# A change to a kernel

A Trainium2 kernel in raw Bass. Each change is traced through the code before it is run; then its result is given, and at the end why.

## The inputs

From the reference program:

~~~python
kernel_name = 'mk_decoder_preln_d4_seqx_r8_a1d446'
~~~

The reference program's inputs, by name, type and shape:

~~~text
x: float32 [8, 256, 128]
ctx_1024: float32 [8, 256, 128]
mask_BxS_ik0: int32 [8, 256]
mask_Bx1xSxS2_ff0: float32 [8, 1, 256, 256]
L0_attn_wq: float32 [128, 128]
L0_attn_wk: float32 [128, 128]
L0_attn_wv: float32 [128, 128]
L0_attn_wo: float32 [128, 128]
L0_attn_norm1_w: float32 [128]
L0_attn_norm2_w: float32 [128]
L0_attn_w1: float32 [512, 128]
L0_attn_w2: float32 [128, 512]
L0_attn_w3: float32 [512, 128]
L0_xattn_Wq: float32 [128, 128]
L0_xattn_bq: float32 [128]
L0_xattn_Wk: float32 [128, 128]
L0_xattn_bk: float32 [128]
L0_xattn_Wv: float32 [128, 128]
L0_xattn_bv: float32 [128]
L0_xattn_Wo: float32 [128, 128]
L0_xattn_bo: float32 [128]
L0_ffn_router_w: float32 [8, 128]
L0_ffn_router_b: float32 [8]
L0_ffn_temperature: float32 [1]
L0_ffn_wg: float32 [8, 128, 256]
L0_ffn_wp: float32 [8, 128, 256]
L0_ffn_wo: float32 [8, 256, 128]
L1_attn_qkv_w: float32 [384, 128]
L1_attn_qkv_b: float32 [384]
L1_attn_proj_w: float32 [128, 128]
L1_attn_proj_b: float32 [128]
L1_xattn_wq: float32 [128, 128]
L1_xattn_wk: float32 [128, 128]
L1_xattn_wv: float32 [128, 128]
L1_xattn_wo: float32 [128, 128]
L1_xattn_bq: float32 [128]
L1_xattn_bk: float32 [128]
L1_xattn_bv: float32 [128]
L1_xattn_bo: float32 [128]
L1_ffn_w_gate: float32 [512, 128]
L1_ffn_w_up: float32 [512, 128]
L1_ffn_w_down: float32 [128, 512]
L2_attn_Wqkv: float32 [384, 128]
L2_attn_bqkv: float32 [384]
L2_attn_gq: float32 [128]
L2_attn_gk: float32 [128]
L2_attn_Wout: float32 [128, 128]
L2_attn_bout: float32 [128]
L2_attn_gout: float32 [128]
L2_xattn_Wq: float32 [128, 1024]
L2_xattn_bq: float32 [1024]
L2_xattn_Wk: float32 [128, 1024]
L2_xattn_bk: float32 [1024]
L2_xattn_Wv: float32 [128, 1024]
L2_xattn_bv: float32 [1024]
L2_xattn_Wo: float32 [1024, 128]
L2_xattn_bo: float32 [128]
L2_ffn_gate_w: float32 [128, 8]
L2_ffn_gate_b: float32 [8]
L2_ffn_w1: float32 [8, 128, 256]
L2_ffn_b1: float32 [8, 256]
L2_ffn_w2: float32 [8, 128, 256]
L2_ffn_b2: float32 [8, 256]
L2_ffn_wg: float32 [8, 256, 256]
L2_ffn_bg: float32 [8, 256]
L2_ffn_w3: float32 [8, 256, 128]
L2_ffn_b3: float32 [8, 128]
L3_attn_qkv_w: float32 [384, 128]
L3_attn_proj_w: float32 [128, 128]
L3_attn_proj_b: float32 [128]
L3_xattn_Wq: float32 [128, 128]
L3_xattn_bq: float32 [128]
L3_xattn_Wk: float32 [128, 128]
L3_xattn_bk: float32 [128]
L3_xattn_Wv: float32 [128, 128]
L3_xattn_bv: float32 [128]
L3_xattn_Wo: float32 [128, 128]
L3_xattn_bo: float32 [128]
L3_ffn_w1: float32 [512, 128]
L3_ffn_b1: float32 [512]
L3_ffn_w2: float32 [128, 512]
L3_ffn_b2: float32 [128]
~~~

## The kernel

This version passes the check below. Parts that the changes do not touch are left out, as marked.

~~~python
import itertools
from contextlib import ExitStack, contextmanager
import numpy as np
import concourse.bass as bass
from concourse import mybir
P = 128
SEQS, SEQ, D = 8, 256, 128
TILES = SEQS * SEQ // P
PT = 4
PAIR = PT * P
PAIRS = TILES // PT
HEADS, HD = 16, 8
GROUPS = 4
Q_PARTS, K_PARTS = (0, 0, 1, 1, 0, 2), (0, 1, 0, 1, 2, 0)
# ... lines 15 to 26 left out
class Link:
    def __init__(self, eng, sem):
        self.eng, self.sem, self.n = eng, sem, 0
    def tick(self, ins):
        self.n += 1
        ins.then_inc(self.sem, 1)
        return self.n
    def upto(self, n):
        self.eng.wait_ge(self.sem, n)
    def settle(self):
        self.eng.wait_ge(self.sem, self.n)
# ... lines 38 to 40 left out
class Core:
    def __init__(self, nc, ctx, layout, ks):
        self.nc, self.layout, self.ks = nc, layout, ks
        sb = lambda name, shape, dt=F32: ctx.enter_context(nc.sbuf_tensor(name, shape, dt))
        self.x = sb("x", [P, TILES * D])
        self.ctxT = sb("ctxT", [P, TILES * P])
# ... lines 47 to 51 left out
        self.mv = sb("mv", [P, TILES, 2])
        self.rstd = sb("rstd", [P, TILES])
# ... lines 54 to 63 stand in the diff
        names = [f"{n}_{b}" for n in ("w_loaded", "x_loaded") for b in range(BUFS)] + ["y_stored_0", "y_stored_1"]
        names += [f"row_{t}" for t in range(TILES)]
        self.routed = {n: ctx.enter_context(nc.semaphore(n)) for n in names}
# ... lines 67 to 70 left out
        self.sems, self.ctx = {}, ctx
        self.ident = self.c("ident")
    def c(self, name):
        o, n = self.layout["const"][name]
        return self.const[:, o:o + n]
    def psb(self, bank):
        return self.ps[:, bank, 0:256].bitcast(BF16)
    def sem(self, name):
        if name not in self.sems:
            self.sems[name] = self.held.enter_context(self.nc.semaphore(name))
        return self.sems[name]
# ... lines 82 to 105 left out
def load_weights(C, eng, k, packed):
    w = C.layout[SUBLAYERS[k]]["_width"]
    h = w // 2
    for a, b in ((0, h), (h, w)):
        eng.dma_start(C.region(k)[:, a:b], packed[SUBLAYERS[k]][:, a:b]).then_inc(C.weights_loaded[k], 16)
def start_sublayer(C, k, ks, packed, setup=None):
# ... lines 112 to 140 left out
    moments(v, L, C, [C.xt(i, t) for t in range(PT)])
# ... lines 142 to 159 left out
def centre_pair(v, C, m, xn, ready):
    for t in range(PT):
        n = m * PT + t
        v.tensor_scalar(xn[:, t, :], C.x[:, n * D:(n + 1) * D], C.mv[:, n, 0:1], C.rstd[:, n:n + 1],
                        ALU.subtract, ALU.mult).then_inc(ready, 1)
# ... lines 165 to 184 left out
class Place:
    def __init__(self, tau, window, jobs):
        self.tau, self.jobs = tau, jobs
        self.n, self.t = divmod(tau, window)
    def job(self, t, ahead):
        m = self.n + ahead
        return m if self.t == t and 0 <= m < self.jobs else None
def attend8(C, k, ks, packed, *, cross, rope=False, causal=False, boundary=None, inner=None):
    nc, w, ps, S = C.nc, C.weights(k), C.ps, C.sem
    kk, V, maxs = C.keys, C.values, C.maxs
    GP, WINDOW = HEADS // 2, HEADS
    SLOTS = PAIRS * WINDOW
# ... lines 197 to 203 stand in the diff
        xn = sb("xn", [P, TILES if rope else PT, D])
        hn = sb("hn", [P, PT, D]) if rope else xn
        hT = sb("hT", [P, PAIR])
# ... lines 207 to 213 stand in the diff
        sums = sb("sums", [P, 2, 2, 4])
        att = sb("att", [P, 2 * PT, D])
# ... lines 216 to 226 left out
            idx = sb("idx", [P, PAIR])
        half = [slice(64 * j, 64 * j + 64) for j in range(2)]
# ... lines 229 to 243 stand in the diff
                at = ks.index(k)
                if at + 1 < len(ks):
                    load_weights(C, sp, ks[at + 1], packed)
                if boundary is not None:
# ... lines 248 to 255 stand in the diff
                def beside_maximum(p):
                    if 0 < p.tau <= SLOTS:
                        g.wait_ge(S("maxs_ready"), p.tau)
                def rotate(m, n):
# ... lines 260 to 286 stand in the diff
                for p in places:
                    for stage, t, ahead, n in stages:
                        m = p.job(t, ahead)
# ... lines 290 to 292 left out
                    if boundary is not None:
                        for b in range(2):
                            for kt in range(2):
                                m = p.job(4 + 2 * b + kt, 1)
                                if m is not None:
                                    if b == kt == 0:
                                        g.wait_ge(S("ranks_ready"), 2 * (m + 1))
                                        if m >= 2:
                                            g.wait_ge(S("p_ready"), WINDOW * (m - 1))
# ... lines 302 to 312 left out
                    else:
                        m = p.job(10, -1)
                        if m is not None:
                            g.wait_ge(S("added"), m + 1)
# ... lines 317 to 320 left out
            def _(v):
# ... lines 322 to 350 left out
                def prepare(m):
# ... lines 352 to 356 left out
                    one = mv[:, m % 2, :, :]
# ... lines 358 to 360 left out
                    first, second, shift = (rstd[:, m % 2, n, :] for n in range(3))
# ... lines 362 to 385 left out
                def add_max(s):
                    m, b, gp = slot(s)
                    v.wait_ge(S("maxT_ready"), s + 1)
                    qh = qs[:, m % 2, gp, b * SEQ:(b + 1) * SEQ]
                    v.tensor_tensor(qh, qh, C.psb(BANK_T)[:, 0:SEQ], ALU.add).then_inc(S("max_in_q"), 1)
                def turned(n, col):
                    return ps[:, BANK_T, SEQ:2 * SEQ].rearrange("p (t j e) -> p t j e", t=2, e=32)[:, :, :, col]
                def invert(g):
                    v.wait_ge(S("pv_turned"), g + 1)
                    return L.tick(v.reciprocal(sums[:, g % 2, :, :], turned(g, HD)))
                def normalise(g, inverted):
                    m, b, h0 = g // (2 * GROUPS), g // GROUPS % 2, (g % GROUPS) * 4 * HD
                    if m >= 2:
                        v.wait_ge(S("attT_ps"), m - 1)
                    t0 = m % 2 * PT + 2 * b
                    dst = att[:, t0:t0 + 2, h0:h0 + 4 * HD].rearrange("p t (j d) -> p t j d", d=HD)
# ... lines 402 to 416 stand in the diff
                        maximum(s)
# ... lines 418 to 430 left out
                    if 0 <= s < SLOTS:
                        v.wait_ge(S("m_used"), s + 1)
# ... lines 433 to 446 stand in the diff
                        if m is not None:
# ... lines 448 to 450 left out
                            bv = w("bv").rearrange("p (h d) -> p h d", d=HD)
                            v.tensor_tensor(V[:, m % 2 * PT:(m % 2 + 1) * PT, :, 0:HD],
                                            ps[:, BANK_B, :].rearrange("p (t h d) -> p t h d", t=PT, d=HD),
                                            bcast(bv, 1, [P, PT, HEADS, HD]), ALU.add).then_inc(S("v_ready"), 1)
                    m = p.job(9, -1)
                    if m is not None:
                        v.wait_ge(S("out_ready"), m + 1)
                        if inner is not None:
                            v.tensor_tensor(inner[:, m * PAIR:(m + 1) * PAIR],
                                            xn[:, m * PT:(m + 1) * PT, :].rearrange("p t d -> p (t d)"),
                                            ps[:, BANK_B, :], ALU.add).then_inc(S("added"), 1)
                        else:
                            v.wait_ge(S("bo_added"), m + 1)
                            v.tensor_tensor(xp(m), xp(m), ps[:, BANK_B, :], ALU.add).then_inc(S("added"), 1)
                    if p.t in ((3,) if rope else (3, 12)):
                        for _ in side:
                            pass
                v.wait_ge(S("added"), PAIRS)
# ... lines 469 to 474 stand in the diff
                    if s >= RING:
                        a.wait_ge(S("pv_ready"), (s - RING) // 2 + 1)
                    if causal:
                        a.activation(probs[:, s % RING, :, 0, :], ps[:, BANK_P:BANK_P + 2, 0:SEQ], ACT.Exp,
                                     scale=HD ** -0.5)
                        a.activation(probs[:, s % RING, :, 1, P:SEQ], ps[:, BANK_P:BANK_P + 2, SEQ + P:2 * SEQ],
                                     ACT.Exp, scale=HD ** -0.5).then_inc(S("probs_ready"), 1)
# ... lines 482 to 485 left out
                def centre(m):
                    a.wait_ge(S("rstd_ready"), m + 1)
                    for t in range(PT):
                        ins = a.activation(xn[:, (m * PT if rope else 0) + t, :],
                                           C.x[:, m * PAIR + t * D:m * PAIR + (t + 1) * D], ACT.Identity,
                                           bias=rstd[:, m % 2, 2, t:t + 1], scale=rstd[:, m % 2, 0, t:t + 1])
# ... lines 492 to 500 left out
                for p in places:
# ... lines 502 to 505 left out
                    if not odd and 0 <= g < SLOTS // 2:
# ... lines 507 to 509 left out
                        a.activation(pv[:, g % 2, :], ps[:, BANK_V, 0:SEQ], ACT.Copy).then_inc(S("pv_copied"), 1)
                    for gp in range(GP):
                        t = Q_LAY + gp + 1
                        m = p.job(t % WINDOW, 1 - t // WINDOW)
                        if m is not None:
# ... lines 515 to 532 stand in the diff
                                a.wait_ge(S("pv_ready"), 2 * GROUPS * (m - 1))
                            a.activation(V[:, m % 2 * PT:(m % 2 + 1) * PT, :, 0:HD],
# ... lines 535 to 541 stand in the diff
                            centre(m)
                        m = p.job(6, 1)
                        if m is not None:
                            a.wait_ge(S("xnT_ps"), m + 1)
                            a.activation(hT[:, :], ps[:, BANK_A, :], ACT.Copy).then_inc(S("hT_ready"), 1)
                        for n, t, ahead, bank, bias in ((0, 8, 1, BANK_A, "bq"), (1, 11, 2, BANK_B, "bk")):
                            m = p.job(t, ahead)
                            if m is not None:
# ... lines 550 to 576 stand in the diff
                        pe.wait_ge(S("m_used"), s)
                    if causal:
                        for qt in range(2):
                            for j in range(2):
                                c = qt * SEQ + qt * P
                                pe.matmul(ps[:, BANK_M + j, c:c + P], maskT[:, 0, :], C.identb[:, :],
# ... lines 583 to 604 left out
                def prob_scores(s):
                    m, b, gp = slot(s)
# ... lines 607 to 647 left out
                def turn_values(s, g):
# ... lines 649 to 652 left out
                    pe.wait_ge(S("pv_copied"), g + 1)
                    for t in range(2):
# ... lines 655 to 668 stand in the diff
                                           w("wv"), start=True, stop=True)
# ... lines 670 to 693 stand in the diff
                            pe.wait_ge(S("hT_ready"), m + 1)
                            yield project(m, BANK_A, "wq", hT[:, :], "q_proj")
                        m = p.job(10, 2)
                        if m is not None:
                            if m:
                                pe.wait_ge(S("v_ready"), m)
                            if m >= 3:
                                pe.wait_ge(S("added"), m - 2)
                            yield project(m, BANK_B, "wk", kvT(m), "k_proj")
# ... lines 703 to 709 stand in the diff
                        yield mm.then_inc(S("attT_ps"), 1)
                    m = p.job(8, -1)
                    if m is not None:
                        pe.wait_ge(S("attT_ready"), m + 1)
                        for t in range(PT):
                            mm = pe.matmul(ps[:, BANK_B, t * P:(t + 1) * P], attT[:, t * P:(t + 1) * P], w("wo"),
                                           start=True, stop=True)
                        yield mm.then_inc(S("out_ready"), 1)
                    for gp in range(GP):
                        t = Q_LAY + gp
                        m = p.job(t % WINDOW, 1 - t // WINDOW)
                        if m is not None:
                            if gp == 0:
                                pe.wait_ge(S("q_parts"), m + 1)
                                pe.wait_ge(S("v_ready"), m + 1)
                                if m >= 2:
                                    pe.wait_ge(S("added"), m - 1)
                                if not rope:
# ... lines 728 to 744 stand in the diff
                        turn_values(s, g)
                    if 0 <= s - 1 < SLOTS:
# ... lines 747 to 751 left out
                    else:
                        next(side, None)
# ... lines 754 to 759 stand in the diff
def swiglu(C, k, y):
    nc, w, ps = C.nc, C.weights(k), C.ps
    FT = 4
    PHASES, LAG = 6, 3
    with ExitStack() as ctx:
        sb = lambda name, shape, dt=F32: ctx.enter_context(nc.sbuf_tensor(f"swiglu_{name}", shape, dt))
        hn = sb("hn", [P, 2, PT, D])
        hT = sb("hT", [P, 2, PAIR])
# ... lines 768 to 770 left out
        sem = lambda m: lambda name: C.sem(f"{name}_{m}")
        with C.turn() as block:
            @block.vector
            def _(v):
# ... lines 775 to 785 left out
                def pair(m):
# ... lines 787 to 789 left out
                    if m >= 2:
                        v.wait_ge(sem(m - 2)("added"), 1)
# ... lines 792 to 808 left out
                    v.tensor_tensor(xs, xs, ps[:, B + 1, :], ALU.add).then_inc(S("added"), 1)
                weave([pair(m) for m in range(PAIRS)], PHASES, LAG)
                v.wait_ge(sem(PAIRS - 1)("added"), 1)
# ... lines 812 to 817 left out
                        a.wait_ge(sem(m - 2)("added"), 1)
# ... lines 819 to 833 left out
            def _(pe):
                def pair(m):
# ... lines 836 to 839 left out
                        pe.wait_ge(sem(m - 2)("added"), 1)
# ... lines 841 to 846 left out
                    for h in range(2):
                        for f in (2 * h, 2 * h + 1):
                            if f >= 2:
                                pe.wait_ge(S("gated_ready"), f - 1)
                            bank = B + 2 * (f % 2)
# ... lines 852 to 865 left out
def choose_two(v, L, C, g, sel, top, n, tmp):
    m, c, cm = tmp
    first = bcast(C.c("first"), 1, [P, n, 8])
# ... lines 869 to 881 left out
class Sorting:
    def __init__(self, C, name, nth, experts, sb):
        self.C, self.nth, self.experts = C, nth, experts
# ... lines 885 to 889 left out
        self.before = sb("before", [P, P])
# ... lines 891 to 899 left out
        self.slot = sb("slot", [P, G])
# ... lines 901 to 906 left out
        self.table = sb("table", [P, HALVES * SLICES], I32)
        self.wt = sb("wt", [P, BUFS, self.lay["_width"]])
# ... lines 909 to 911 left out
    def part(self, j, name):
# ... lines 913 to 920 left out
    def constants(self, g):
        C, E, ready = self.C, 8, self.C.sem("constants")
        first = C.c("first")
# ... lines 924 to 931 left out
        S, n, ps = self.C.sem, TILES * 8, self.C.ps
# ... lines 933 to 941 left out
        C, S, E, G = self.C, self.C.sem, 8, 2 * TILES
        n, W, ps = TILES * E, HALVES * SLICES, self.C.ps
# ... lines 944 to 986 left out
        C, S = self.C, self.C.sem
# ... lines 988 to 991 left out
        S, G, W, ps = self.C.sem, 2 * TILES, HALVES * SLICES, self.C.ps
# ... lines 993 to 1001 left out
        C, S = self.C, self.C.sem
# ... lines 1003 to 1027 left out
        C, S = self.C, self.C.sem
# ... lines 1029 to 1033 left out
        C, S = self.C, self.C.sem
# ... lines 1035 to 1041 left out
        C, S = self.C, self.C.sem
# ... lines 1043 to 1065 left out
    S = C.sem
    for n in range(TILES):
        pe.wait_ge(S("xn_odd" if n % 2 else "xn_even"), n // 2 + 1)
        mm = pe.transpose(C.ps[:, n // PT, (n % PT) * P:(n % PT + 1) * P], xn[:, n, :], C.ident)
# ... lines 1070 to 1084 left out
        self.C, self.nth = C, nth
    def fetch(self, g, m):
        C = self.C
# ... lines 1088 to 1096 left out
        C = self.C
# ... lines 1098 to 1103 left out
        C = self.C
# ... lines 1105 to 1114 left out
def sinkhorn_moe(C, k, ks, packed):
    nc, w, ps = C.nc, C.weights(k), C.ps
    E, FT, ROUNDS, N = 8, 2, 3, SLICE
    LOGITS, RANKS, TABLE = 7, 6, 5
    with ExitStack() as ctx:
        sb = lambda name, shape, dt=F32: ctx.enter_context(nc.sbuf_tensor(f"moe0_{name}", shape, dt))
        R = Sorting(C, "experts0", C.routings(), packed["experts0"], sb)
        xn = sb("xn", [P, TILES, D])
        shift = sb("shift", [P, TILES])
        hT = sb("hT", [P, 2, PAIR])
# ... lines 1125 to 1296 left out
        C.tail = Return(C, R.nth)
def top2_moe(C, k, ks, packed):
    nc, w, ps = C.nc, C.weights(k), C.ps
    E, FT, N = 8, 2, SLICE
    LOGITS, RANKS, TABLE = 7, 6, 5
    with ExitStack() as ctx:
        sb = lambda name, shape, dt=F32: ctx.enter_context(nc.sbuf_tensor(f"moe2_{name}", shape, dt))
        R = Sorting(C, "experts2", C.routings(), packed["experts2"], sb)
        xn = sb("xn", [P, TILES, D])
        shift = sb("shift", [P, TILES])
        hT = sb("hT", [P, 2, PAIR])
# ... lines 1308 to 1433 left out
        C.tail = Return(C, R.nth)
# ... lines 1435 to 1441 left out
    nc, w, ps = C.nc, C.weights(k), C.ps
# ... lines 1443 to 1445 left out
        sb = lambda name, shape, dt=F32: ctx.enter_context(nc.sbuf_tensor(f"flow_{name}", shape, dt))
        xn = sb("xn", [P, 2, PT, D])
        hT = sb("hT", [P, 2, PAIR])
# ... lines 1449 to 1473 left out
        ones = C.c("ones")
        sem = lambda m: lambda name: C.sem(f"{name}_{m}")
# ... lines 1476 to 1513 left out
                        v.wait_ge(sem(m - 2)("added"), 1)
# ... lines 1515 to 1562 left out
                    v.tensor_tensor(xs, xs, ps[:, B + 2, :], ALU.add).then_inc(S("added"), 1)
                weave([pair(m) for m in range(PAIRS)], PHASES, LAG)
                v.wait_ge(sem(PAIRS - 1)("added"), 1)
# ... lines 1566 to 1575 left out
                        a.wait_ge(sem(m - 2)("added"), 1)
# ... lines 1577 to 1617 left out
                        pe.wait_ge(sem(m - 2)("added"), 1)
# ... lines 1619 to 1675 left out
        mm = pe.transpose(C.ps[:, turn_bank, t * P:(t + 1) * P], att[:, t, :], C.ident)
# ... lines 1677 to 1679 left out
        mm = pe.matmul(C.ps[:, out_bank, t * P:(t + 1) * P], attT[:, t * P:(t + 1) * P], w("proj"),
                       start=True, stop=True)
# ... lines 1682 to 1689 left out
    nc, w, ps = C.nc, C.weights(k), C.ps
# ... lines 1691 to 1694 left out
        sb = lambda name, shape, dt=F32: ctx.enter_context(nc.sbuf_tensor(f"lin_{name}", shape, dt))
        xn = sb("xn", [P, 2, PT, D])
        hT = sb("hT", [P, 2, PAIR])
# ... lines 1698 to 1727 left out
        heads, ones = C.c("heads"), C.c("ones")
        sem = lambda m: lambda name: C.sem(f"{name}_{m}")
# ... lines 1730 to 1741 left out
                        v.wait_ge(sem(m - 2)("added"), 1)
# ... lines 1743 to 1811 left out
                    v.tensor_tensor(xs, xs, o[:, r, :, :].rearrange("p t d -> p (t d)"), ALU.add).then_inc(S("added"), 1)
                weave([pair(m) for m in range(PAIRS)], PHASES, LAG)
                v.wait_ge(sem(PAIRS - 1)("added"), 1)
# ... lines 1815 to 1830 left out
                        g.wait_ge(sem(m - 2)("added"), 1)
# ... lines 1832 to 1843 left out
                        a.wait_ge(sem(m - 2)("added"), 1)
# ... lines 1845 to 1886 left out
                        pe.wait_ge(sem(m - 2)("added"), 1)
# ... lines 1888 to 1940 left out
    nc, w, ps = C.nc, C.weights(k), C.ps
# ... lines 1942 to 1945 left out
        sb = lambda name, shape, dt=F32: ctx.enter_context(nc.sbuf_tensor(f"blocks_{name}", shape, dt))
        xn = sb("xn", [P, 2, PT, D])
        hT = sb("hT", [P, 2, PAIR])
# ... lines 1949 to 1964 left out
        sem = lambda m: lambda name: C.sem(f"{name}_{m}")
# ... lines 1966 to 1998 left out
                        v.wait_ge(sem(m - 2)("added"), 1)
# ... lines 2000 to 2037 left out
                    v.tensor_tensor(xs, xs, ps[:, B0, :], ALU.add).then_inc(S("added"), 1)
                weave([pair(m) for m in range(PAIRS)], PHASES, LAG)
                v.wait_ge(sem(PAIRS - 1)("added"), 1)
# ... lines 2041 to 2046 left out
                        a.wait_ge(sem(m - 2)("added"), 1)
# ... lines 2048 to 2071 left out
                        pe.wait_ge(sem(m - 2)("added"), 1)
# ... lines 2073 to 2123 left out
def bit_ffn(C, k, ks, packed):
    nc, w, ps = C.nc, C.weights(k), C.ps
    F, FT = 4 * D, 4
    PHASES, LAG = 7, 4
    with ExitStack() as ctx:
        sb = lambda name, shape, dt=F32: ctx.enter_context(nc.sbuf_tensor(f"bit_{name}", shape, dt))
# ... lines 2130 to 2133 left out
        wt = sb("wt", [P, 3, F])
# ... lines 2135 to 2151 left out
        sem = lambda m: lambda name: C.sem(f"{name}_{m}")
        bf16 = lambda bank: ps[:, bank, :].bitcast(BF16)
        with C.turn() as block:
# ... lines 2155 to 2175 left out
                        v.wait_ge(sem(m - 2)("added"), 1)
# ... lines 2177 to 2226 left out
                v.wait_ge(sem(PAIRS - 1)("added"), 1)
# ... lines 2228 to 2250 left out
                        a.wait_ge(sem(m - 2)("added"), 1)
# ... lines 2252 to 2278 left out
            def _(pe):
                def pair(m):
# ... lines 2281 to 2285 left out
                        pe.wait_ge(sem(m - 2)("added"), 1)
# ... lines 2287 to 2294 left out
                    for half in range(2):
                        for t in range(2 * half, 2 * half + 2):
                            bank = B + 2 * (t % 2)
# ... lines 2298 to 2319 left out
                pe.matmul(ps[:, 7, 0:4], C.c("ones"), wscale[:, :], start=True, stop=True).then_inc(C.sem("sums"), 1)
                weave([pair(m) for m in range(PAIRS)], PHASES, LAG)
def int8_ffn(C, k, ks, packed, out):
    nc, w, ps = C.nc, C.weights(k), C.ps
    F, FT, EPS = 4 * D, 4, 1e-8
    HALF = TILES // 2
    with ExitStack() as ctx:
        sb = lambda name, shape, dt=F32: ctx.enter_context(nc.sbuf_tensor(f"int8_{name}", shape, dt))
# ... lines 2328 to 2407 left out
                    v.tensor_tensor(xs, xs, ps[:, 4 + m, :], ALU.add).then_inc(S("added"), 1)
# ... lines 2409 to 2513 left out
def wide_attention(C, k, ks, packed, maskd):
    nc, w, S, ps = C.nc, C.weights(k), C.sem, C.ps
    DK, M = 64, 8
    SLOTS = SEQS * M
    BANK_S, BANK_T, BANK_V, BANK_A, BANK_B = 0, 2, 4, 6, 7
    QK = 6
    half = [slice(DK * j, DK * j + DK) for j in range(2)]
    with ExitStack() as ctx:
        sb = lambda name, shape, dt=F32: ctx.enter_context(nc.sbuf_tensor(f"wide_{name}", shape, dt))
        xn = sb("xn", [P, 2, D])
        hT = sb("hT", [P, SEQ])
# ... lines 2525 to 2528 left out
        kk = sb("k", [P, 4, SEQ])
        bq = sb("bq", [P, M])
        V = sb("v", [P, 2, 2, M * P])
# ... lines 2532 to 2547 left out
        with C.turn() as block:
# ... lines 2549 to 2567 left out
            def _(v):
# ... lines 2569 to 2583 left out
                def prepare(m):
# ... lines 2585 to 2587 left out
                    one = mv[:, m % 2, :, :]
# ... lines 2589 to 2591 left out
                    first, shift = rstd[:, m % 2, 0, :], rstd[:, m % 2, 1, :]
# ... lines 2593 to 2603 left out
                for p in places:
# ... lines 2605 to 2625 left out
                    if 0 <= s - 1 < SLOTS:
# ... lines 2627 to 2631 left out
                        for j in range(2):
                            for qt in range(2):
                                one = pr[:, r % 3, j, qt, :]
# ... lines 2635 to 2647 left out
                    if m is not None:
                        v.wait_ge(S("out_ready"), m + 1)
                        v.wait_ge(S("bo_added"), m + 1)
                        v.tensor_tensor(xp(m), xp(m), ps[:, BANK_B, 0:SEQ], ALU.add).then_inc(S("added"), 1)
# ... lines 2652 to 2654 left out
                v.wait_ge(S("added"), SEQS)
            @block.scalar
            def _(a):
                a.wait_ge(C.weights_loaded[k], 32)
                a.wait_ge(S("bias_scaled"), 1)
                for p in places:
# ... lines 2661 to 2669 left out
                    if m is not None:
                        a.wait_ge(S("hT_ps"), m + 1)
                        a.activation(hT[:, :], ps[:, BANK_B, 0:SEQ], ACT.Copy).then_inc(S("hT_ready"), 1)
                    m, u = projected(p.tau - 1)
                    if m is not None:
                        a.wait_ge(S("qk_proj"), M * m + u + 1)
                        a.activation(q[:, u % 4, :], ps[:, BANK_A, 0:SEQ], ACT.Identity, bias=bq[:, u:u + 1],
                                     scale=DK ** -0.5)
                        a.activation(kk[:, u % 4, :], ps[:, BANK_A, SEQ:2 * SEQ], ACT.Identity,
                                     bias=w("bk")[:, u:u + 1]).then_inc(S("qk_copied"), 1)
# ... lines 2680 to 2683 left out
                    if 0 <= s < SLOTS:
                        a.wait_ge(S("masked"), s + 1)
                        for j in range(2):
                            for qt in range(2):
                                n = 2 * j + qt
                                ins = a.activation(pr[:, s % 3, j, qt, :], sc[:, s % 2, j, qt, :], ACT.Exp,
                                                   bias=nm[:, s % 2, n:n + 1], accum_out=sums[:, s % 2, n:n + 1])
                        ins.then_inc(S("exp_done"), 1)
                    m = p.job(6, 2)
                    if m is not None:
# ... lines 2694 to 2696 left out
                        for t in range(2):
                            a.activation(xn[:, t, :], C.x[:, m * SEQ + t * D:m * SEQ + (t + 1) * D], ACT.Identity,
                                         bias=rstd[:, m % 2, 1, t:t + 1], scale=rstd[:, m % 2, 0, t:t + 1])\
# ... lines 2700 to 2705 stand in the diff
                    pe.wait_ge(S("qk_copied"), s + 1)
                    if s:
                        pe.wait_ge(S("scores_used"), 4 * s)
                    for qt in range(2):
                        for j in range(2):
                            mm = pe.matmul(ps[:, BANK_S + j, qt * SEQ:(qt + 1) * SEQ],
                                           q[half[j], u % 4, qt * P:(qt + 1) * P], kk[half[j], u % 4, :],
# ... lines 2713 to 2739 left out
                def beside(p):
                    m, u = projected(p.tau)
                    if m is not None:
# ... lines 2743 to 2747 left out
                        yield pe.matmul(ps[:, BANK_A, SEQ:2 * SEQ], w("wk")[:, u * P:(u + 1) * P], cT(m),
                                        start=True, stop=True).then_inc(S("qk_proj"), 1)
                    for n in range(4):
                        m = p.job(n + 1, 1)
                        if m is not None:
                            if n:
                                pe.wait_ge(S("v_ready"), 4 * m + n)
                            elif m >= 3:
                                pe.wait_ge(S("added"), m - 2)
# ... lines 2757 to 2793 left out
                        pass
def decoder(nc, xd, ctxTd, boundary, maskd, packed, layout, out, normed, expert_out, ks):
# ... lines 2796 to 2801 stand in the diff
                    yield C.lay[:, 0, part, :].rearrange("p (h r) -> p h r", r=64)[:, :, HD * slot:HD * (slot + 1)]
        with C.turn() as block:
            @block.sync
            def _(sp):
                sp.dma_start(C.const[:, :], packed["const"]).then_inc(C.const_loaded, 16)
# ... lines 2807 to 2832 stand in the diff
                a.wait_ge(C.const_loaded, 16)
                a.wait_ge(C.sem("lay_cleared"), 1)
                for dst in lay_rows(1):
                    L.tick(a.activation(dst, C.ident.rearrange("p (h d) -> p h d", d=HD), ACT.Copy))
# ... lines 2837 to 2866 left out
        attend8(C, k, ks, packed, cross=False, rope=True, causal=True, inner=inner)
# ... lines 2868 to 2879 left out
def constants():
# ... lines 2881 to 2894 left out
    aug = np.zeros((2, 64), f)
# ... lines 2896 to 2909 left out
def pack(a):
# ... lines 2911 to 2915 left out
    def by_expert(m):
        e, kk, n = m.shape
# ... lines 2918 to 2922 left out
    parts = {
# ... lines 2924 to 2957 left out
    for name, part in parts.items():
# ... lines 2959 to 2989 left out
~~~

## The check

Each version is built for the chip and then run in the instruction-level simulator with its race detector on. The run must end, and the outputs must be finite and agree with the reference within bounds. A version can fail by a data race, a semaphore race, a deadlock, NaN or inf, wrong values, a read of memory that it has not written, or a refusal by the build. The simulator fills memory that was never written with NaN and refuses most reads of bytes that still belong to an earlier tile. The race detector takes semaphore waits and drains, with what follows from them, as order. Queue order serves between TensorE's matmuls and transposes, except in the row-tile case below; on another engine it does not order a compute instruction's write after an earlier compute instruction's read, whatever the distance. It also counts as data races, when nothing orders them, two engines on one PSUM bank and 32-partition quadrant, reads included; two matmuls from different row tiles of one tiling mode into one bank and quadrant; and two Pool instructions in which different Q7 cores both read or both write the same 16 partitions, the cores being counted from each operand's start partition. A wait on an engine's compute instruction covers its earlier compute instructions. Most reads of SBUF or PSUM bytes last written under another tensor's name are refused, padding included.

## Change 1, to the kernel above

~~~diff
--- before.py
+++ after.py
@@ -54,10 +54,12 @@
         self.nwt = [sb("newton_a", [P, 64]), sb("newton_v", [P, 64])]
         self.ps = ctx.enter_context(nc.psum_tensor("ps", [P, 8, 512], F32))
         self.lay = sb("lay", [P, 1, 3, HEADS * 64], BF16)
+        self.klay = sb("klay", [P, 3, HEADS // 2, P], BF16)
         self.keys = sb("keys", [P, 2, HEADS // 2, PAIR], BF16)
         self.values = sb("values", [P, 2 * PT, HEADS, 32])
         self.maxs = sb("maxs", [P, 2, 2, P], BF16)
         self.loaded = ctx.enter_context(nc.semaphore("loaded"))
+        self.context_loaded = ctx.enter_context(nc.semaphore("context_loaded"))
         self.const_loaded = ctx.enter_context(nc.semaphore("const_loaded"))
         self.stored = ctx.enter_context(nc.semaphore("stored"))
         self.weights_loaded = [ctx.enter_context(nc.semaphore(f"weights_loaded_{n}")) for n in SUBLAYERS]
@@ -197,7 +199,9 @@
     RING = 4
     BANK_M, BANK_P, BANK_T, BANK_V, BANK_A, BANK_B = 0, 2, 4, 5, 6, 7
     masked = boundary is not None or causal
-    Q_LAY = 12
+    Q_LAY = 13 if rope else 12
+    KEY_BANKS = (BANK_P, BANK_P + 1, BANK_T, BANK_V)
+    KEYS_AT = -5 if rope else -8
     lay_bank = lambda gp: (BANK_B, BANK_A)[gp % 2]
     with ExitStack() as ctx:
         sb = lambda name, shape, dt=F32: ctx.enter_context(nc.sbuf_tensor(f"{SUBLAYERS[k]}_{name}", shape, dt))
@@ -207,7 +211,9 @@
         rotc = sb("rotc", [P, 2, 2, PAIR]) if rope else None
         full = rotc[:, :, 0, :] if rope else sb("full", [P, 2, PAIR])
         rest = rotc[:, :, 1, :] if rope else sb("rest", [P, 2, PAIR])
-        parts = sb("parts", [P, 2, 3, PAIR], BF16)
+        q_parts = sb("q_parts", [P, 3, PAIR], BF16)
+        k_parts = sb("k_parts", [P, 2, 3, PAIR], BF16)
+        table = sb("table", [P, 1])
         qs = sb("qs", [P, 2, GP, PAIR], BF16)
         probs = sb("probs", [P, RING, 2, 2, SEQ])
         pv = sb("pv", [P, 2, SEQ])
@@ -229,15 +235,26 @@
         kvT = lambda m, a=0, b=PAIR: C.ctxT[:, m * PAIR + a:m * PAIR + b] if cross else hT[:, a:b]
         xp = lambda m: C.x[:, m * PAIR:(m + 1) * PAIR]
         slot = lambda s: (s // WINDOW, s % WINDOW // GP, s % GP)
+        parts = lambda m, n, part: k_parts[:, m % 2, part, :] if n else q_parts[:, part, :]
+        def parts_free(eng, m, n):
+            if n == 0:
+                if m:
+                    eng.wait_ge(S("q_laid"), GP * m)
+            elif m == 2:
+                eng.wait_ge(S("keys_placed"), GP)
+            elif m > 2:
+                eng.wait_ge(S("k_laid"), 192 * (m - 2))
         places = [Place(tau, WINDOW, PAIRS) for tau in range(-3 * WINDOW, SLOTS + 12)]
-        def lay_keys(eng, m, halves):
+        def rope_bank(m, n):
+            return BANK_A if m else (BANK_A, BANK_B, BANK_M, BANK_M + 1)[n]
+        def lay_keys(eng, m):
             eng.wait_ge(S("k_parts"), m + 1)
             if m >= 2:
                 eng.wait_ge(S("p_ready"), WINDOW * (m - 1))
             for part_slot, part in enumerate(K_PARTS):
-                for j in halves:
+                for j in range(2):
                     r0 = 64 * j + HD * part_slot
-                    eng.dma_start(kk[r0:r0 + HD, m % 2, :, :], parts[half[j], 1, part, :]).then_inc(S("k_laid"), 16)
+                    eng.dma_start(kk[r0:r0 + HD, m % 2, :, :], parts(m, 1, part)[half[j]]).then_inc(S("k_laid"), 16)
         with C.turn() as block:
             @block.sync
             def _(sp):
@@ -248,8 +265,8 @@
                     for m in range(PAIRS):
                         sp.dma_start(bnd[:, m, :], boundary[0:1, m * PAIR:(m + 1) * PAIR].to_broadcast([P, PAIR]))\
                           .then_inc(S("boundary_loaded"), 16)
-                for m in range(PAIRS):
-                    lay_keys(sp, m, range(1 if m == 0 else 2))
+                for m in range(1, PAIRS):
+                    lay_keys(sp, m)
             @block.gpsimd
             def _(g):
                 L = Link(g, S("pool_step"))
@@ -260,27 +277,26 @@
                     g.wait_ge(S("rotated"), 4 * m + (4, 2)[n])
                     L(g.tensor_tensor(full[:, n, :], rotc[:, n, 0, :], rotc[:, n, 1, :], ALU.add))
                 def first(m, n):
-                    if m:
-                        g.wait_ge(S("q_laid"), GP * m) if n == 0 else g.wait_ge(S("k_laid"), 192 * m)
-                    L(g.tensor_copy(parts[:, n, 0, :], full[:, n, :]))
+                    parts_free(g, m, n)
+                    L(g.tensor_copy(parts(m, n, 0), full[:, n, :]))
                 def remainder(m, n):
                     if not rope:
                         g.wait_ge(S(("q_full", "k_full")[n]), m + 1)
-                    L(g.tensor_tensor(rest[:, n, :], full[:, n, :], parts[:, n, 0, :], ALU.subtract))
+                    L(g.tensor_tensor(rest[:, n, :], full[:, n, :], parts(m, n, 0), ALU.subtract))
                 def second(m, n):
-                    if m and not rope:
-                        g.wait_ge(S("q_laid"), GP * m) if n == 0 else g.wait_ge(S("k_laid"), 192 * m)
-                    L(g.tensor_copy(parts[:, n, 1, :], rest[:, n, :]))
+                    if not rope:
+                        parts_free(g, m, n)
+                    L(g.tensor_copy(parts(m, n, 1), rest[:, n, :]))
                 def third(m, n):
-                    g.tensor_tensor(parts[:, n, 2, :], rest[:, n, :], parts[:, n, 1, :], ALU.subtract)\
+                    g.tensor_tensor(parts(m, n, 2), rest[:, n, :], parts(m, n, 1), ALU.subtract)\
                      .then_inc(S(("q_parts", "k_parts")[n]), 1)
                 if causal:
                     g.tensor_copy(maskT[:, 0, :], C.c("causalT")).then_inc(S("mask_ready"), 1)
                 g.wait_ge(C.weights_loaded[k], 32)
                 if rope:
-                    stages = [(rotate, 9, 2, 1), (first, 10, 2, 1), (remainder, 11, 2, 1), (second, 12, 2, 1),
-                              (third, 13, 2, 1), (rotate, 14, 2, 0), (first, 15, 2, 0), (remainder, 0, 1, 0),
-                              (second, 1, 1, 0), (third, 2, 1, 0)]
+                    stages = [(rotate, 8, 1, 1), (first, 8, 1, 1), (remainder, 9, 1, 1), (second, 9, 1, 1),
+                              (third, 10, 1, 1), (rotate, 11, 1, 0), (first, 11, 1, 0), (remainder, 12, 1, 0),
+                              (second, 12, 1, 0), (third, 13, 1, 0)]
                 else:
                     stages = [(remainder, 9, 1, 0), (second, 10, 1, 0), (third, 11, 1, 0),
                               (remainder, 12, 2, 1), (second, 13, 2, 1), (third, 14, 2, 1)]
@@ -402,15 +418,22 @@
                     L.upto(inverted)
                     v.tensor_tensor(dst, turned(g, slice(0, HD)), bcast(sums[:, g % 2, :, :], 3, [P, 2, 4, HD]),
                                     ALU.mult).then_inc(S("normalised"), 1)
+                def copy_key(gp):
+                    v.wait_ge(S("keys_placed"), gp + 1)
+                    v.tensor_scalar(kk[:, 0, gp, :], ps[:, KEY_BANKS[gp % 4], :], C.c("aug")[:, 0:1], None, ALU.add)\
+                     .then_inc(S("keys_copied"), 1)
                 v.wait_ge(C.weights_loaded[k], 32)
                 side = iter(())
                 for p in places:
                     s = p.tau
+                    if p.tau == KEYS_AT + 1:
+                        for gp in range(GP):
+                            copy_key(gp)
                     if boundary is not None:
                         m = p.job(0, 1)
                         if m is not None:
                             side = ranks(m)
-                    m = p.job(10, 3) if rope else p.job(4, 2)
+                    m = p.job(10, 2) if rope else p.job(4, 2)
                     if m is not None:
                         side = prepare(m)
                     if 0 <= s < SLOTS:
@@ -433,14 +456,15 @@
                         v.tensor_tensor(rows_of(s)[:, :, :, AUG], whole(s), rows_of(s)[:, :, :, AUG + 1],
                                         ALU.subtract).then_inc(S("maxs_ready"), 1)
                     if rope:
-                        for n, a, t, table in ((1, 0, 7, "cosK"), (1, 1, 8, "sinK"),
-                                               (0, 0, 9, "cosF"), (0, 1, 10, "sinF")):
-                            m = p.job(t, 2)
+                        for n, a, t, angles in ((1, 0, 7, "cosK"), (1, 1, 8, "sinK"),
+                                                (0, 0, 9, "cosF"), (0, 1, 10, "sinF")):
+                            m = p.job(t, 1)
                             if m is not None:
                                 v.wait_ge(S("qk_proj"), 4 * m + 2 * (1 - n) + a + 1)
                                 if m:
                                     v.wait_ge(S(("q_parts", "k_parts")[n]), m)
-                                v.tensor_tensor(rotc[:, n, a, :], ps[:, BANK_A, :], C.c(table), ALU.mult)\
+                                v.tensor_tensor(rotc[:, n, a, :], ps[:, rope_bank(m, 2 * (1 - n) + a), :], C.c(angles),
+                                                ALU.mult)\
                                  .then_inc(S("rotated"), 1)
                     else:
                         m = p.job(5, 1)
@@ -469,6 +493,7 @@
             @block.scalar
             def _(a):
                 L = Link(a, S("scalar_step"))
+                a.activation(table[:, :], C.c("ones")[:, 0:1], ACT.Exp)
                 a.wait_ge(C.weights_loaded[k], 32)
                 def exps(s):
                     a.wait_ge(S("p_ready"), s + 1)
@@ -515,18 +540,18 @@
                             a.wait_ge(S("q_laid"), GP * m + gp + 1)
                             a.activation(qs[:, m % 2, gp, :], ps[:, lay_bank(gp), :], ACT.Copy).then_inc(S("q_ready"), 1)
                     if rope:
-                        m = p.job(4, 2)
+                        m = p.job(4, 1)
                         if m is not None:
                             a.wait_ge(S("rms_ready"), m + 1)
                             if m:
                                 a.wait_ge(S("xnT_ps"), m)
                             centre(m)
                             rescale(m)
-                        m = p.job(6, 2)
+                        m = p.job(6, 1)
                         if m is not None:
                             a.wait_ge(S("xnT_ps"), m + 1)
                             a.activation(hT[:, :], ps[:, BANK_A, :], ACT.Copy, scale=w("norm1")).then_inc(S("hT_ready"), 1)
-                        m = p.job(5, 1)
+                        m = p.job(11, 1)
                         if m is not None:
                             a.wait_ge(S("v_proj"), m + 1)
                             if m >= 2:
@@ -535,7 +560,7 @@
                                          ps[:, BANK_B, :].rearrange("p (t h d) -> p t h d", t=PT, d=HD), ACT.Copy)\
                              .then_inc(S("v_ready"), 1)
                     else:
-                        m = p.job(13, 2)
+                        m = p.job(2, 1)
                         if m is not None:
                             if m:
                                 a.wait_ge(S("xnT_ps"), m)
@@ -550,27 +575,30 @@
                                 a.wait_ge(S(("q_proj", "k_proj")[n]), m + 1)
                                 if m:
                                     a.wait_ge(S(("q_parts", "k_parts")[n]), m)
-                                    a.wait_ge(S("q_laid"), GP * m) if n == 0 else a.wait_ge(S("k_laid"), 192 * m)
+                                parts_free(a, m, n)
                                 a.activation(full[:, n, :], ps[:, bank, :], ACT.Identity, bias=w(bias))
-                                a.activation(parts[:, n, 0, :], ps[:, bank, :], ACT.Identity, bias=w(bias))\
+                                a.activation(parts(m, n, 0), ps[:, bank, :], ACT.Identity, bias=w(bias))\
                                  .then_inc(S(("q_full", "k_full")[n]), 1)
                     m = p.job(7, -1)
                     if m is not None:
                         a.wait_ge(S("attT_ps"), m + 1)
                         a.activation(attT[:, :], ps[:, BANK_B, :], ACT.Copy).then_inc(S("attT_ready"), 1)
-                    if p.tau == -WINDOW:
-                        lay_keys(a, 0, (1,))
             @block.tensor
             def _(pe):
                 pe.wait_ge(C.weights_loaded[k], 32)
+                if cross:
+                    pe.wait_ge(C.context_loaded, 16)
                 if causal:
                     pe.wait_ge(S("mask_ready"), 1)
                 def max_scores(s):
                     m, b, gp = slot(s)
                     if s % WINDOW < GP:
                         pe.wait_ge(S("q_ready"), GP * m + gp + 1)
+                    if s < GP:
+                        pe.wait_ge(S("keys_copied"), gp + 1)
                     if s % WINDOW == 0:
-                        pe.wait_ge(S("k_laid"), 192 * (m + 1))
+                        if m:
+                            pe.wait_ge(S("k_laid"), 192 * m)
                         if boundary is not None:
                             pe.wait_ge(S("mask_ready"), 4 * (m + 1))
                     if s:
@@ -655,14 +683,28 @@
                         mm = pe.transpose(ps[:, BANK_T, SEQ + t * P:SEQ + (t + 1) * P], pv[:, g % 2, t * P:(t + 1) * P],
                                           C.ident)
                     mm.then_inc(S("pv_turned"), 1)
+                def place_key(gp):
+                    bank = KEY_BANKS[gp % 4]
+                    if gp == 0:
+                        pe.wait_ge(S("k_parts"), 1)
+                    if gp >= 4:
+                        pe.wait_ge(S("keys_copied"), gp - 3)
+                    for part in range(3):
+                        mm = pe.matmul(ps[:, bank, :], C.klay[:, part, gp, :], parts(0, 1, part), start=part == 0,
+                                       stop=part == 2)
+                    mm.then_inc(S("keys_placed"), 1)
                 def project(m, bank, wt, src, done):
                     pe.matmul(ps[:, bank, :], w(wt), src, start=True, stop=True).then_inc(S(done), 1)
                 def beside(p):
-                    m = p.job(4, 1)
+                    m = p.job(10 if rope else 4, 1)
                     if m is not None:
                         if m:
                             pe.wait_ge(S("q_ready"), GP * m - 1)
-                        elif not rope:
+                            if rope and m >= 2:
+                                pe.wait_ge(S("added"), m - 1)
+                        elif rope:
+                            pe.wait_ge(S("rotated"), 2)
+                        else:
                             pe.wait_ge(S("k_full"), 1)
                         for t in range(PT):
                             mm = pe.matmul(ps[:, BANK_B, t * P:(t + 1) * P], kvT(m, t * P, (t + 1) * P),
@@ -670,24 +712,25 @@
                             if t == 1:
                                 yield
                         yield mm.then_inc(S("v_proj"), 1)
-                    m = p.job(5, 2 if rope else 1)
+                    m = p.job(5, 1)
                     if m is not None:
                         if m:
-                            pe.wait_ge(S("q_ready"), GP * (m - 1) if rope else GP * m)
+                            pe.wait_ge(S("q_ready"), GP * m)
                         for t in range(PT):
                             pe.wait_ge(S("xn_ready"), PT * m + t + 1)
                             mm = pe.transpose(ps[:, BANK_A, t * P:(t + 1) * P], hn[:, t, :], C.ident)
                         yield mm.then_inc(S("xnT_ps"), 1)
                     if rope:
-                        m = p.job(6, 2)
+                        m = p.job(6, 1)
                         if m is not None:
                             pe.wait_ge(S("hT_ready"), m + 1)
-                            yield project(m, BANK_A, "wk", hT[:, :], "qk_proj")
+                            yield project(m, rope_bank(m, 0), "wk", hT[:, :], "qk_proj")
                         for n, t, wt in ((1, 7, "wk_swapped"), (2, 8, "wq"), (3, 9, "wq_swapped")):
-                            m = p.job(t, 2)
+                            m = p.job(t, 1)
                             if m is not None:
-                                pe.wait_ge(S("rotated"), 4 * m + n)
-                                yield project(m, BANK_A, wt, hT[:, :], "qk_proj")
+                                if m:
+                                    pe.wait_ge(S("rotated"), 4 * m + n)
+                                yield project(m, rope_bank(m, n), wt, hT[:, :], "qk_proj")
                     else:
                         m = p.job(7, 1)
                         if m is not None:
@@ -703,7 +746,7 @@
                     m = p.job(6, -1)
                     if m is not None:
                         pe.wait_ge(S("normalised"), 2 * GROUPS * (m + 1))
-                        if m + 2 < PAIRS:
+                        if m + 2 < PAIRS and not rope:
                             pe.wait_ge(S("v_ready"), m + 3)
                         for t in range(PT):
                             mm = pe.transpose(ps[:, BANK_B, t * P:(t + 1) * P], att[:, m % 2 * PT + t, :], C.ident)
@@ -728,17 +771,20 @@
                                     pe.wait_ge(S("k_full"), min(m + 2, PAIRS))
                             elif gp == 1:
                                 if rope:
-                                    pe.wait_ge(S("rotated"), 4 * min(m + 2, PAIRS))
+                                    pe.wait_ge(S("rotated"), 4 * (m + 1))
                             else:
                                 pe.wait_ge(S("q_ready"), GP * m + gp - 1)
                             for part in range(3):
                                 mm = pe.matmul(ps[:, lay_bank(gp), :], C.lay[:, 0, part, gp * P:(gp + 1) * P],
-                                               parts[:, 0, part, :], start=part == 0, stop=part == 2)
+                                               parts(m, 0, part), start=part == 0, stop=part == 2)
                                 if part < 2:
                                     yield
                             yield mm.then_inc(S("q_laid"), 1)
                 for p in places:
                     s = p.tau
+                    if p.tau == KEYS_AT:
+                        for gp in range(GP):
+                            place_key(gp)
                     side = beside(p)
                     g, odd = divmod(s - 6, 2)
                     if not odd and 0 <= g < SLOTS // 2:
@@ -754,6 +800,8 @@
                     if 0 <= s + 1 < SLOTS:
                         max_scores(s + 1)
                     if 0 <= s - 1 < SLOTS:
+                        if s == 1:
+                            pe.wait_ge(S("keys_copied"), GP)
                         prob_scores(s - 1)
                     for _ in side:
                         pass
@@ -2700,6 +2748,7 @@
                              .then_inc(S("xn_ready"), 1)
             @block.tensor
             def _(pe):
+                pe.wait_ge(C.context_loaded, 16)
                 pe.wait_ge(C.weights_loaded[k], 32)
                 def scores(s):
                     u = s % M
@@ -2796,6 +2845,10 @@
     with ExitStack() as ctx:
         C = Core(nc, ctx, layout, ks)
         C.normed, C.expert_out = normed, expert_out
+        def klay_rows(slot):
+            dst = C.klay[:, K_PARTS[slot], :, :].rearrange("p g (j r) -> p g j r", r=64)
+            return (dst[:, :, :, HD * slot:HD * (slot + 1)],
+                    C.ident.rearrange("p (j d g) -> p g j d", j=2, d=HD))
         def lay_rows(half):
             for slot, part in enumerate(Q_PARTS):
                 if slot % 2 == half:
@@ -2807,26 +2860,31 @@
                 sp.dma_start(C.x[:, :].rearrange("p (t d) -> p t d", d=D),
                              xd.rearrange("(t p) d -> p t d", p=P)).then_inc(C.loaded, 16)
                 load_weights(C, sp, ks[0], packed)
-                sp.dma_start(C.ctxT[:, :], ctxTd).then_inc(C.loaded, 16)
+                sp.dma_start(C.ctxT[:, :], ctxTd).then_inc(C.context_loaded, 16)
             @block.gpsimd
             def _(g):
                 L = Link(g, C.sem("pool_step"))
+                g.memset(C.klay[:, :, :, :], 0.0).then_inc(C.sem("klay_cleared"), 1)
                 L.tick(g.memset(C.maxs[:], 0.0))
                 L.tick(g.memset(C.values[:, :, :, HD:HD + 1], 1.0))
                 L(g.memset(C.values[:, :, :, HD + 1:32], 0.0))
-                L(g.memset(C.keys[96:128, :, :, :], 1.0))
+                L(g.memset(C.keys[96:128, 1, :, :], 1.0))
             @block.vector
             def _(v):
                 L = Link(v, C.sem("vector_step"))
                 v.memset(C.lay[:, :, :, :], 0.0).then_inc(C.sem("lay_cleared"), 1)
-                L.tick(v.memset(C.keys[32:64, :, :, :], 1.0))
+                L.tick(v.memset(C.keys[32:64, 1, :, :], 1.0))
                 v.wait_ge(C.const_loaded, 16)
                 v.wait_ge(C.sem("lay_cleared"), 1)
                 L.tick(v.tensor_copy(C.identb[:, :], C.ident))
                 for dst in lay_rows(0):
                     L.tick(v.tensor_copy(dst, C.ident.rearrange("p (h d) -> p h d", d=HD)))
+                v.wait_ge(C.sem("klay_cleared"), 1)
+                for slot in range(len(K_PARTS)):
+                    dst, one = klay_rows(slot)
+                    L.tick(v.tensor_copy(dst, one))
                 L.settle()
-                v.wait_ge(C.loaded, 32)
+                v.wait_ge(C.loaded, 16)
             @block.scalar
             def _(a):
                 L = Link(a, C.sem("scalar_step"))
~~~

### Trace

**Step 1. Inventory, in diff order.**
- Core: `klay` [P,3,8,128] BF16 (6144 B), semaphore `context_loaded`.
- attend8 constants: `Q_LAY` 13 for rope; `KEY_BANKS` = 2,3,4,5; `KEYS_AT` -5 or -8.
- `parts` becomes `q_parts` (3072 B) and a double-buffered `k_parts` (6144 B); `table` [P,1] is new.
- New `parts_free` and `rope_bank`; `lay_keys` covers both halves and is issued by sync for m = 1..3 only.
- Pool: `first`, `second`, `third` index through `parts`; rope stages move one window later.
- Vector: `copy_key`, the `prepare` place, and rotation one window later from `rope_bank`.
- Scalar: a dummy Exp, rope places moved, v copy at (11,1), non-rope `centre` at (2,1), `lay_keys(a, 0, (1,))` gone.
- Tensor: `place_key`, context wait, new waits in `max_scores`, v projection at t=10 for rope, v_ready wait dropped at attT for rope.
- wide_attention: context wait. decoder: klay fill, smaller key memsets, `loaded` 16.

**Step 2. Does klay reproduce the DMA placement?** The DMA sent source partition 64j+8d+g to row 64j+8·slot+d of key group g. `klay_rows` gives destination [p,g,j,d] at column 64j+8·slot+d, and the source `"p (j d g) -> p g j d"` is ident[p, 64j+8d+g]. The same pairs result. Each row takes one part by one 1.0, so the sum over three parts is that bf16 value exactly. Both operands are BF16, N=512 is one bank, and `tensor_scalar` has one PSUM input with a [P,1] SBUF scalar. That is legal by the Trainium skill's PSUM page, which allows one PSUM tensor input and does not count pointer scalars.

**Step 3. Rows 48–63 and 112–127 of keys buffer 0.** Memsets now cover only buffer 1. `copy_key` writes all 128 partitions of `kk[:, 0, gp, :]` for gp 0..7, so every byte is written. Later `lay_keys(2)` replaces 48 rows of each half and leaves the added constant. The filling of `aug` is in left-out lines; `np.zeros((2, 64))` has the shape of two halves of 64 rows. Nothing printed contradicts ones there.

**Step 4. klay initialisation.** Pool memset increments `klay_cleared`; Vector waits on it before the six copies, and `L.settle()` ends them. The tensor engine reads it in a later turn. Ordered by printed waits inside the turn.

**Step 5. Who guards ctxT?** `loaded` now gets 16 from x, and Vector waits for 16. ctxT's 16 goes to `context_loaded`, awaited by the tensor engine under `if cross` and in wide_attention. The printed reader `kvT` is a matmul operand, behind that wait.

**Step 6. place_key and copy_key, as a cycle?** PAIRS=4, WINDOW=16. Rope: Pool finishes `third` for k of m=0 at (10,1), tau -6. PE at -5 places gp 0..3 in banks 2..5, then needs `keys_copied` 1 for gp 4. Vector reaches its copies at tau -4; its last rotation before that is tau -6, needing qk_proj 4 from PE tau -7. Nothing printed on Vector needs PE tau -5 or later. Non-rope: k_parts 1 comes at (14,2), tau -18, before -8; Vector's v work at -11 uses PE -12. Both progress.

**Step 7. Are banks 2..5 released before attention uses them?** Bank refill for gp≥4 waits `keys_copied` gp-3, the reader of that bank. `prob_scores(0)` runs at tau 1 after `keys_copied` 8. The max transpose into bank 4 follows maxima that Vector issues after its copies. `max_scores(0..7)` waits `keys_copied` gp+1 before reading kk. Closed.

**Step 8. Rope m=0 in banks 6,7,0,1 without rotated waits.** The four projections have distinct banks, so no rewrite occurs. Bank 7 is reused by v at tau -6 after `rotated` 2. Bank 7 again by q lay gp 0 after `v_ready` 1. Bank 6 by gp 1 after `rotated` 4. Banks 0 and 1 first see max_scores at tau -1, after PE has waited q_parts 1, which follows rotated 4. No conflict.

**Step 9. Rope bank 7 in the middle, m=2 (window 1).** Lay gp 6 of m=1 is at tau 19; xnT at 21 waits q_ready 16. attT of 0 at tau 22, out at 24, Vector's add at 25; v projection of m=2 at 26 waits q_ready 15 and added 1. Scalar copies v at 27; q lay gp 0 at 29 waits q_parts 3, v_ready 3, added 1. Each write waits for the former reader.

**Step 10. The dropped v_ready wait on the last trips.** In window 3 no xnT is issued, so what releases gp 6 in bank 7 before attT of m=2 at tau 54? `max_scores(54)` at tau 53 waits q_ready 31, and gp 6 of m=3 is count 31. At tau 70, attT of m=3 waits normalised 32, issued on Vector after its add of m=2. The removal loses nothing.

**Step 11. Same-place dependencies at t=5 and t=13.** PE at t=5 needs gp 7's Scalar copy, now also at t=5; that copy needs q_laid from PE t=4. The Scalar exps ahead of it are left out, but PE at t=6 already waits for Scalar's hT at t=6 behind the same lines. At t=13 PE needs Pool's `third` q of that place; Pool may wait maxs_ready up to tau, which uses max_scores already issued. No cycle appears.

**Step 12. k_laid counts.** Now m=1 gives 12·16=192, m=2 gives 384, m=3 gives 576; PE waits 192·m at slots 16, 32, 48. Can m=2's increments fill m=1's wait? Sync waits p_ready 16 before m=2; prob_scores(15) is at PE tau 16, after max_scores(16) waited 192. So batches never mix. The Trainium skill's DMA page warns of sharing a semaphore in flight; this ordering answers it. That p_ready also orders DMA writes to buffer 0 after copy_key and its readers.

**Step 13. k_parts reuse.** m=2 waits keys_placed 8, the end of the PE reads of buffer 0. m=3 waits k_laid 192, m=1's DMAs done. Rope waits in `first`; non-rope in Scalar and again in `second`. `q_parts` still waits q_laid 8m.

**Step 14. hT, V, centre.** Scalar's hT for m+1 waits xnT_ps m+2, behind v projection m on PE. V for m≥2 waits pv_ready 8(m-1). Non-rope centre(0) at -14 follows prepare at -28 and precedes xnT at -11. Rope prepare keeps its distance to centre. `table` is written and never read, and `ones` is constant.

**Step 15. Space.** Growth is about 9.2 KiB in attention and 6 KiB elsewhere; the total cannot be formed from the printed lines.

**Step 16. Weighing.** No fault was found. The riskiest access is Vector's full write of keys buffer 0, closed by the `keys_copied` waits in `max_scores` and before `prob_scores`, then p_ready for the DMA. Residual risk lies in the unseen `aug` values and total space. The forecast is a pass.

Verdict before the run: it passes the check (chance of passing: 83 in 100).

### Result

The version passed the check. It also gave the right result on a Trainium2 chip.

## Why change 1 passed

A near version deadlocked:

~~~text
DeadlockException: Deadlock detected!
simulate(): machine quiescent with 19 timeline(s) still parked — deadlock:
  Core 0: PE waits for ACT, ACT waits for PE.
  Core 0: PE is stuck at I-2583 (Matmult, kernel.py:752): v_ready (Sem176) is 2 and must be >= 3. ACT I-1418 (Activation, kernel.py:559) would add 1, but comes 20 instructions after I-1390, where ACT is stuck; 1 more instruction would add to it.
  Core 0: ACT is stuck at I-1390 (EventSemaphore, just before kernel.py:535): pv_ready (Sem179) is 9 and must be >= 10. PE I-2599 (Matmult, kernel.py:669) would add 1, but comes 14 instruc
~~~

From that version to this one:

~~~diff
--- before.py
+++ after.py
@@ -747,5 +747,5 @@
                     if m is not None:
                         pe.wait_ge(S("normalised"), 2 * GROUPS * (m + 1))
-                        if m + 2 < PAIRS:
+                        if m + 2 < PAIRS and not rope:
                             pe.wait_ge(S("v_ready"), m + 3)
                         for t in range(PT):
~~~

The near version broke at a wait before a write of bank 7 (`BANK_B`) under rope. The change moves the v projection to `p.job(10 if rope else 4, 1)` and its Scalar copy to `p.job(11, 1)`. For m=2 they now fall at tau 26 and 27, where they were at 20 and 21. The transposes of attention output m=0, `p.job(6, -1)`, stay at tau 22.

In the near version those transposes still wait `v_ready` m + 3 = 3. The message shows just that: PE holds with `v_ready` at 2, and ACT's copy that would add 1 comes 20 instructions after the place where ACT is stuck. ACT is stuck on `pv_ready` >= 10, whose PE increment comes after PE's wait. Each waits for the other; that follows from the code's order and the message.

`and not rope` drops the wait. Order in bank 7 survives without it. The last writer before tau 22 is query lay gp 6 of m=1, whose copy is `q_ready` 15, and the xnT transposes at tau 21 wait `S("q_ready"), GP * m` = 16. For the outputs of m=2 no xnT comes first, but `max_scores(54)` waits `q_ready` 31, the copy of gp 6 of m=3. The v projection of m=2 then waits `added` 1.

The trace in hindsight. Steps 9 and 10 decided it: they give the attT transposes at tau 22, the v copy at 27, and the waits that free bank 7. They show the dropped wait is not needed; they do not say that keeping it would deadlock.

False: step 1, "rope stages move one window later"; Pool's rope stages move 11 to 15 places, the rotation of k from -23 to -8 for m=0. False: step 15, "about 9.2 KiB in attention"; `q_parts` and `k_parts` take 9216 B, but the removed `parts` took 6144 B, so with `table` the growth is 3076 B.

Step 3 rested on left-out lines for `aug`, and step 15 left the space total open; the pass settles both for this version.

To carry over. When a software pipeline moves a producer to a later place, list every wait on its semaphore that now stands earlier in program order. For a wait that is dropped, name the remaining wait that frees the bank, on the last trips too.
